# A change to a kernel

A Trainium2 kernel in raw Bass. Each change is traced through the code before it is run; then its result is given, and at the end why.

## The inputs

The reference program's inputs, by name, type and shape:

~~~text
x: float32 [16, 128, 512]
ctx_2048: float32 [16, 128, 512]
mask_Bx1xSxS2_ff0: float32 [16, 1, 128, 128]
L0_xattn_Wq: float32 [512, 512]
L0_xattn_bq: float32 [512]
L0_xattn_Wk: float32 [512, 128]
L0_xattn_bk: float32 [128]
L0_xattn_Wv: float32 [512, 128]
L0_xattn_bv: float32 [128]
L0_xattn_Wo: float32 [512, 512]
L0_xattn_bo: float32 [512]
L0_xattn_gamma: float32 [512]
L0_xattn_beta: float32 [512]
L1_xattn_ln1_scale: float32 [512]
L1_xattn_ln1_offset: float32 [512]
L1_xattn_wq1: float32 [512, 2048]
L1_xattn_bq1: float32 [2048]
L1_xattn_wk1: float32 [512, 2048]
L1_xattn_bk1: float32 [2048]
L1_xattn_wv1: float32 [512, 2048]
L1_xattn_bv1: float32 [2048]
L1_xattn_wo1: float32 [2048, 512]
L1_xattn_bo1: float32 [512]
L1_xattn_bias_k1: float32 [1, 1, 16, 128]
L1_xattn_bias_v1: float32 [1, 1, 16, 128]
L1_xattn_ln2_scale: float32 [512]
L1_xattn_ln2_offset: float32 [512]
L1_xattn_wq2: float32 [512, 2048]
L1_xattn_bq2: float32 [2048]
L1_xattn_wk2: float32 [512, 2048]
L1_xattn_bk2: float32 [2048]
L1_xattn_wv2: float32 [512, 2048]
L1_xattn_bv2: float32 [2048]
L1_xattn_wo2: float32 [2048, 512]
L1_xattn_bo2: float32 [512]
L1_xattn_bias_k2: float32 [1, 1, 16, 128]
L1_xattn_bias_v2: float32 [1, 1, 16, 128]
L1_xattn_ln_mlp_scale: float32 [512]
L1_xattn_ln_mlp_offset: float32 [512]
L1_xattn_w_fc1: float32 [512, 2048]
L1_xattn_b_fc1: float32 [2048]
L1_xattn_w_fc2: float32 [2048, 512]
L1_xattn_b_fc2: float32 [512]
~~~

## The kernel

This version passes the check below. Parts that the changes do not touch are left out, as marked.

~~~python
from contextlib import ExitStack
import concourse.bass as bass
from concourse import mybir
P = 128
F32 = mybir.dt.float32
F32R = mybir.dt.float32r
ALU = mybir.AluOpType
ACT = mybir.ActivationFunctionType
AXX = mybir.AxisListType.X
PASSES = ((0, 0), (0, 1), (1, 0))
D = 512
C = D // P
HALVES = 2
SEQ = 8
TB = 2
BT = SEQ // TB
BTOK = BT * P
NH0, HD0 = 32, 16
G0 = 2
UNITS0 = 2 * TB * G0
STEPS0 = UNITS0 * BT
ROWS0 = G0 * SEQ
KV0 = 8
OWN = 5
BUFS0 = 4
Q_AT = {0: 2, 3: 3, 8: 4, 12: 5, 16: 6, 20: 7}
SPLIT_AT = {0: (3, (0,)), 1: (3, (1,)), 2: (3, (2,)), 3: (3, (3,)), 4: (0, (0,)), 5: (0, (1,)), 6: (0, (2,)), 7: (0, (3,)),
            12: (2, (0,)), 13: (2, (1,)), 14: (2, (2,)), 15: (2, (3,)), 20: (1, (0, 1)), 21: (1, (2, 3)),
            22: (3, (0,)), 23: (3, (1,)), 24: (3, (2, 3)), 25: (0, (0,)), 26: (0, (1,)), 27: (0, (2,)), 28: (0, (3,))}
PIECES = sum(len(parts) for _, parts in SPLIT_AT.values())
BO_AT = {8: 0, 9: 1, 10: 2, 11: 3, 16: 4, 17: 5, 18: 6, 19: 7}
ROWS_AT = {9: (0, 0), 10: (0, 1), 11: (0, 2), 13: (0, 3), 17: (1, 0), 18: (1, 1), 19: (1, 2), 21: (1, 3),
           25: (2, 0), 26: (2, 1), 27: (2, 2), 28: (2, 3)}
LAYERS = 2
H1, K1 = 16, 128
G1 = H1 // 2
T1 = P + 1
NB1 = G1 * TB
FG = 8
Q_SLABS = G0 + LAYERS * G1 + FG // 2
V_SLABS = 1 + LAYERS * G1 + FG // 2
COL_BQ0, COL_BK0, COL_BV0, COL_EVEN, COL_ODD = 0, 4, 5, 6, 7
COL_FC1 = 8
COL_LAYER = 24
COL_BQ, COL_BK, COL_BIASK, COL_BIASV, COL_SCALE, COL_OFF = 0, 16, 32, 48, 64, 68
LAYER_COLS = 72
LAYERS_END = COL_LAYER + LAYERS * LAYER_COLS
COL_MLP_SCALE, COL_MLP_OFF = LAYERS_END + COL_SCALE, LAYERS_END + COL_OFF
COLS = COL_MLP_OFF + C
def build(nc, x, xT, cT, mask, wq, wk0, wk, wv0, wv, wo, vec, ident_in, gb_rows, bo_rows, bv_rows, biasv_rows, out):
    ctx = ExitStack()
    with ctx:
        def sb(name, shape, dt=F32):
            return ctx.enter_context(nc.sbuf_tensor(name, shape, dt))
        def sem(name):
            return ctx.enter_context(nc.semaphore(name))
        X = sb("X", [P, SEQ, D])
        at = (nc.sbuf_base + 31) // 32 * 32
        CT = sb("CT", [P, 2, C, SEQ * P], F32R)
        AT = sb("AT", [P, 2, C, SEQ * P], F32R)
        RAWS = [nc.alloc_sbuf_tensor_at(f"raw_{k}", [P, 2, C, SEQ * P], F32, offset=at + i * 8 * C * SEQ * P) for i, k in enumerate("cx")]
        W = sb("W", [P, 4, 2, 1024], F32R)
        RAW = sb("RAW", [P, 4, 1024])
        XN = sb("XN", [P, BT, D])
        HF = sb("HF", [P, 2, BTOK])
        BVR = sb("BVR", [P, 2048])
        BIASVR = sb("BIASVR", [P, 2048])
        BO = sb("BO", [P, D])
        VEC = sb("VEC", [P, COLS])
        BKM = sb("BKM", [P, 2])
        BQS = sb("BQS", [P, LAYERS * H1])
        IDENT = sb("IDENT", [P, P])
        BNS = sb("BNS", [P, BT, 6])
        MV = sb("MV", [P, BT, 2])
        RS = sb("RS", [P, BT])
        NT = sb("NT", [P, BT])
        NS = sb("NS", [P, BT])
        SD = sb("SD", [P, BT])
        MX = sb("MX", [P, BUFS0, 8])
        RC = sb("RC", [P, 2, 8])
        SUM = sb("SUM", [P, BT])
        SUM0 = sb("SUM0", [P, 2, 8])
        WARM = sb("WARM", [P, 2])
        ARENA = 61440
        at = (nc.sbuf_base + 127) // 128 * 128
        sb("arena", [P, ARENA // 4 + 24])
        def in_arena(name, shape, dt, offset):
            n = 4
            for s in shape[1:]:
                n *= s
            assert offset % 32 == 0 and offset + n <= ARENA, (name, offset, n)
            return nc.alloc_sbuf_tensor_at(name, shape, dt, offset=at + offset)
        KZ = in_arena("KZ", [P, 2, SEQ, 2, P], F32R, 0)
        VP = in_arena("VP", [P, SEQ, KV0, 32], F32, 16384)
        P0D = in_arena("P0D", [P, 1024], F32, 24576)
        Q0 = in_arena("Q0", [P, 2, 2, BTOK], F32R, 28672)
        CX0 = in_arena("CX0", [P, 3, 2, BTOK], F32R, 36864)
        KF = in_arena("KF", [P, TB, BTOK], F32, 36864)
        VT = P0D[:].rearrange("p (a n) -> p a n", a=TB)
        P0 = [XN[:, 0:2, :].rearrange("p a n -> p (a n)"), XN[:, 2:4, :].rearrange("p a n -> p (a n)"),
              HF[:].rearrange("p a n -> p (a n)"), P0D[:]]
        PTB = in_arena("PTB", [P, 2, 1024], F32, 49152)
        PT0 = [PTB[:, 0, :], PTB[:, 1, :]]
        ROWV = in_arena("ROWV", [P, 1024], F32, 57344)
        Q = in_arena("Q", [P, BTOK], F32, 0)
        K = in_arena("K", [P, 2, BT, 132], F32, 2048)
        V = in_arena("V", [P, 2, BT, 256], F32, 6272)
        PR = in_arena("PR", [P, BT, 132], F32, 14464)
        PT = in_arena("PT", [P, BTOK], F32, 16576)
        CX = in_arena("CX", [P, 2, 2, BTOK], F32R, 18624)
        HB = in_arena("HB", [P, 2, 2, 2, BTOK], F32R, 32768)
        PS = ctx.enter_context(nc.psum_tensor("PS", [P, 8, 512], F32))
        BA, BB, BC, BD, BS, BPT, BPV = 0, 1, 2, 3, 4, 6, 7
        B0 = BC
        BANKS_MLP = (BS, BS + 1, BPT, BPV)
        BANKS_NEXT, BANKS_WARM, BANKS_LAST = (BA, BS, BS + 1, BPT), (BPV, BD, BB, BA), (BA, BB, BS, BS + 1)
        BANKS_FIRST, BANKS_TURN = (BA, BB, BPV, BS), (BA, BC, BD, BB)
        LAST_ROWS = (BS, BA, BS + 1, BPT)
# ... lines 119 to 127 left out
        zeros_done = sem("zeros_done")
        w_piece = sem("w_piece")
        w_first = sem("w_first")
        out_done = sem("out_done")
        vt_ps, vt_ev, v0_ps, v0_ev, q0_ps, q0_hi, q0_lo = (sem(n) for n in ("vt_ps", "vt_ev", "v0_ps", "v0_ev", "q0_ps", "q0_hi", "q0_lo"))
        k0_ps, k0_hi, k0_lo = (sem(n) for n in ("k0_ps", "k0_hi", "k0_lo"))
        s0_ps, z0, max0, sub0, exp0, sum0, rc0, norm0 = (sem(n) for n in ("s0_ps", "z0", "max0", "sub0", "exp0", "sum0", "rc0", "norm0"))
        t0_ps, t0_ev, pv0_ps = (sem(n) for n in ("t0_ps", "t0_ev", "pv0_ps"))
        cx0_hi, cx0_lo, o0_ps = (sem(n) for n in ("cx0_hi", "cx0_lo", "o0_ps"))
        own_mid, own_done = sem("own_mid"), sem("own_done")
        ln_stats, ln_step, sd_done = sem("ln_stats"), sem("ln_step"), sem("sd_done")
        xn_done, tr_ps, f_done, at_hi, at_lo = (sem(n) for n in ("xn_done", "tr_ps", "f_done", "at_hi", "at_lo"))
        bo_tile, bo_added, vb_done = sem("bo_tile"), sem("bo_added"), sem("vb_done")
        q_ps, q_ev, k_ps, k_ev, v_ps, v_ev = (sem(n) for n in ("q_ps", "q_ev", "k_ps", "k_ev", "v_ps", "v_ev"))
        s_ps, max_done, exp_done, rc_done, norm_done = (sem(n) for n in ("s_ps", "max_done", "exp_done", "rc_done", "norm_done"))
        t_ps, t_ev, pv_ps, cx_hi, cx_lo, o_ps, xadd = (sem(n) for n in ("t_ps", "t_ev", "pv_ps", "cx_hi", "cx_lo", "o_ps", "xadd"))
        h_ps, gelu_done, h_hi, h_lo, m_ps, madd = (sem(n) for n in ("h_ps", "gelu_done", "h_hi", "h_lo", "m_ps", "madd"))
        waited = sem("waited")
        block = ctx.enter_context(nc.Block())
        def slab3(t, n):
            return t.rearrange("p (c n) -> p c n", n=n)
        def source(i, p, a):
            return (CT, AT)[i % 2][:, a, 2 * p:2 * p + 2, i // 2 * BTOK:(i // 2 + 1) * BTOK]
        def raw_source(i, p):
            return RAWS[i % 2][:, 1, 2 * p:2 * p + 2, i // 2 * BTOK:(i // 2 + 1) * BTOK]
        def down_bank(gp, m, t, tail):
            if tail:
                return BPT + t % 2
            return BC + (t if gp or m >= 2 else t % 2)
        def norm_index(hf, ly):
            return hf * (LAYERS + 1) + ly
        def jj0(u):
            return u // 4 * 2 + u % 2
        def tile0(s):
            return s // 8 % 2 * BT + s % 4
        def layer_cols(ly):
            return COL_LAYER + ly * LAYER_COLS
        def half_units(hf, ly):
            return (hf * LAYERS + ly) * NB1
        def x_count(hf, n):
            return n * BT + (hf + 1) * ROWS0
        def take_wait(eng):
            eng.sem_inc(waited, 1)
# ... lines 171 to 173 left out
            def load_src(hf, i):
                for p in range(2):
                    raw = half((cT, xT)[i % 2], hf)[:, i // 2].rearrange("a p c t -> (a p) c t")
                    sp.dma_start(raw_source(i, p), raw[:, 2 * p:2 * p + 2, :]).then_inc(ld_src[i][p], 16)
            def load_x(hf, tb):
                sp.dma_start(X[:, tb * BT:(tb + 1) * BT, :], half(x, hf)[:, tb * BT:(tb + 1) * BT].rearrange("a b p n -> p (a b) n")).then_inc(ld_x[tb], 16)
            def load_masks(hf):
                sp.dma_start(BIASVR[:, 0:SEQ * P].rearrange("p (b t) -> p b t", b=SEQ),
                             half(mask, hf).rearrange("a p b t -> (a p) b t")).then_inc(ld_masks, 16)
# ... lines 183 to 249 left out
            def store(hf, tb):
                sp.wait_ge(madd, (hf + 1) * FG * TB * BT - (TB - 1 - tb) * 2 * BT)
                sp.dma_start(half(out, hf)[:, tb * BT:(tb + 1) * BT].rearrange("a b p n -> p (a b) n"),
                             X[:, tb * BT:(tb + 1) * BT, :]).then_inc(out_done, 16)
# ... lines 254 to 280 left out
        def split(eng, hi_op, n, count, width=1024):
# ... lines 282 to 288 left out
        def _(pool):
            def copy_hi(out, in_):
                return nc.gpsimd.tensor_scalar(out, in_, 1.0, 0.0, ALU.mult, ALU.add)
            def psplit(n, count, width=1024):
                split(nc.gpsimd, copy_hi, n, count, width)
            def add_bo(tb):
                nc.gpsimd.tensor_tensor(X[:, tb * BT:(tb + 1) * BT, :], X[:, tb * BT:(tb + 1) * BT, :],
                                        BO[:].unsqueeze(1).to_broadcast([P, BT, D]), ALU.add).then_inc(bo_added, 1)
            def clear():
                nc.gpsimd.memset(VP[:], 0.0).then_inc(zeros_done, 1)
            def low(i, p):
                pool.wait_ge(src_hi[i], p + 1)
                nc.gpsimd.tensor_tensor(source(i, p, 1), raw_source(i, p), source(i, p, 0).bitcast(F32),
                                        ALU.subtract).then_inc(src_lo[i], 1)
            clear()
            psplit(1, 0, 512)
            pool.wait_ge(w_hi[0], 1)
            for j in range(2):
                cut = lambda t: t.rearrange("p (c n) -> p c n", n=256)[:, :, j * P:(j + 1) * P]
                nc.gpsimd.tensor_tensor(cut(W[:, 0, 1, :]), cut(RAW[:, 0, :]), cut(W[:, 0, 0, :].bitcast(F32)),
                                        ALU.subtract).then_inc((w_first, w_ready[0])[j], 1)
            pool.wait_ge(w_hi[2], 1)
            nc.gpsimd.tensor_tensor(W[:, 2, 1, 0:512], RAW[:, 2, 0:512], W[:, 2, 0, 0:512].bitcast(F32),
                                    ALU.subtract).then_inc(w_ready[2], 1)
            low(2, 0)
            low(2, 1)
            for hf in range(HALVES):
                nq, nv = hf * Q_SLABS, hf * V_SLABS
                def sub(s):
                    pool.wait_ge(max0, hf * STEPS0 + (s + 1))
                    z = P0[s % BUFS0].rearrange("p (h t) -> p h t", t=P)[:, OWN:KV0, :]
                    nc.gpsimd.tensor_tensor(z, z, MX[:, s % BUFS0, OWN:KV0].unsqueeze(2).to_broadcast([P, KV0 - OWN, P]),
                                            ALU.add).then_inc(sub0, 1)
                def norm(s):
                    pool.wait_ge(rc0, hf * STEPS0 + (s + 1))
                    z = P0[s % BUFS0].rearrange("p (h t) -> p h t", t=P)
                    nc.gpsimd.tensor_tensor(z, z, RC[:, s % 2, :].unsqueeze(2).to_broadcast([P, KV0, P]),
                                            ALU.mult).then_inc(norm0, 1)
                def pieces(n, parts, s):
                    count = (nv if n in (1, 2) else nq) + (0 if s < 4 else 1 if s < 25 else G0)
                    if parts[0] == 0:
                        pool.wait_ge(ld[n], count * 16 + 16)
                        if n == 0:
                            pool.wait_ge(q0_ps, hf * UNITS0 + (4 if s < 25 else UNITS0))
                        elif n == 1:
                            pool.wait_ge(k0_ps, (hf + 1) * TB)
                        elif n == 2:
                            pool.wait_ge(v0_ps, (hf + 1) * TB)
                        elif s > 4:
                            pool.wait_ge(o0_ps, hf * ROWS0 + 8)
                        elif hf:
                            pool.wait_ge(m_ps, hf * FG * TB * BT)
                    take_wait(pool)
                    for c in parts:
                        cols = slice(c * 256, (c + 1) * 256)
                        done = sum(len(p[1]) for k, p in SPLIT_AT.items() if k < s) + c - parts[0]
                        copy_hi(W[:, n, 0, cols], RAW[:, n, cols]).then_inc(w_piece, 1)
                        pool.wait_ge(w_piece, hf * PIECES + (done + 1))
                        ins = nc.gpsimd.tensor_tensor(W[:, n, 1, cols], RAW[:, n, cols], W[:, n, 0, cols].bitcast(F32), ALU.subtract)
                        if c == 3:
                            ins.then_inc(w_ready[n], 1)
                            pool.sem_inc(w_hi[n], 1)
                def add_bo_tile(t):
                    if t == 0:
                        pool.wait_ge(ld_bo, hf * 64 + 16)
                    if t % BT == 0:
                        pool.wait_ge(ld_x[t // BT], hf * 16 + 16)
                    nc.gpsimd.tensor_tensor(X[:, t, :], X[:, t, :], BO[:], ALU.add).then_inc(bo_tile, 1)
                def sub_rows(ly, part):
                    pool.wait_ge(ld_rows[part], (hf * LAYERS + ly) * 32 + 32)
                    rows = slice(part * 1024, (part + 1) * 1024)
                    nc.gpsimd.tensor_tensor(BVR[:, rows], BVR[:, rows], BIASVR[:, rows] if ly or part else ROWV[:],
                                            ALU.subtract).then_inc(vb_done, 1)
                sub(0)
                sub(1)
                norm(0)
                sub(2)
                for s in range(STEPS0):
                    if s + 1 < STEPS0:
                        norm(s + 1)
                    if s == STEPS0 - 2:
                        sub_rows(0, 0)
                    if s + 3 < STEPS0:
                        sub(s + 3)
                    if s in BO_AT:
                        add_bo_tile(BO_AT[s])
                    if s in SPLIT_AT:
                        n, parts = SPLIT_AT[s]
                        pieces(n, parts, s)
                def weights(n, h):
                    pool.wait_ge(rc_done, n * 2 + (h + 1))
                    nc.gpsimd.tensor_tensor(PR[:, :, 0:P], PR[:, :, 0:P],
                                            RC[:, 0, 0:BT].unsqueeze(2).to_broadcast([P, BT, P]),
                                            ALU.mult).then_inc(norm_done, 1)
                def add_layer_bo(ly, tb):
                    pool.wait_ge(ld_bo, (hf * 4 + ly) * 16 + 32)
                    pool.wait_ge(xn_done, norm_index(hf, ly) * TB + (tb + 1))
                    add_bo(tb)
                for ly in range(LAYERS):
# ... lines 388 to 442 left out
        def _(pe):
# ... lines 444 to 474 left out
            for hf in range(HALVES):
# ... lines 476 to 478 left out
                def k0(tb):
                    pe.wait_ge(w_ready[1], nv + 1)
                    if tb:
                        pe.wait_ge(v0_ev, (hf + 1) * TB)
                    elif hf:
                        pe.wait_ge(gelu_done, hf * FG * TB * 2)
                    w = W[:, 1, :, 0:C * P].rearrange("p a (c n) -> p a c n", n=P)
                    triple(PS[:, BB, :], lambda c, a: w[:, a, c, :],
                           lambda c, b: CT[:, b, c, tb * BTOK:(tb + 1) * BTOK], C, None, (2 * tb, hf)).then_inc(k0_ps, 1)
# ... lines 488 to 503 left out
                def q0(u, rows_done=0):
                    g, tb, j = u // 4, u // 2 % 2, u % 2
                    if hf == 0 and u == 0:
                        pe.wait_ge(w_first, 1)
                    else:
                        pe.wait_ge(w_ready[0], nq + (g + 1))
                    if u:
                        pe.wait_ge(q0_lo, u0 + u)
                    elif hf:
                        pe.wait_ge(gelu_done, hf * FG * TB * 2)
                    if rows_done:
                        pe.wait_ge(xadd, x0 + rows_done)
                    project(BA, 0, 256, j * P, AT, tb, q0_ps, None, (2 * tb + 1, hf) if j == 0 and u < 4 else None)
                def s0_(s):
                    u, b = s // 4, s % 4
                    pe.wait_ge(q0_lo, u0 + (u + 1))
                    pe.wait_ge(k0_lo, hf * TB + (tile0(s) // BT + 1))
                    if s:
                        pe.wait_ge(z0, s0 + s)
                    elif hf:
                        pe.wait_ge(madd, hf * FG * TB * BT - BT)
                    for k, (a, c) in enumerate(PASSES):
                        for i in range(4):
                            rows = slice(32 * i, 32 * i + 32)
                            ins = nc.tensor.matmul(PS[:, B0 + i, 0:256],
                                                   Q0[rows, u % 2, a, b * P:(b + 1) * P],
                                                   KZ[rows, c, tile0(s), :, :], start=(k == 0), stop=(k == 2))
                    ins.then_inc(s0_ps, 1)
                def t0(s):
                    pe.wait_ge(norm0, s0 + (s + 1))
                    if s:
                        pe.wait_ge(t0_ev, s0 + s)
                    elif hf:
                        pe.wait_ge(madd, hf * FG * TB * BT)
                    for h in range(KV0):
                        ins = nc.tensor.transpose(PS[:, BPT + h // 4, h % 4 * P:(h % 4 + 1) * P],
                                                  P0[s % BUFS0][:, h * P:(h + 1) * P], IDENT[:])
                    ins.then_inc(t0_ps, 1)
                def pv0(s):
                    u, b = s // 4, s % 4
                    pe.wait_ge(t0_ev, s0 + (s + 1))
                    if s == 0:
                        pe.wait_ge(k0_hi, (hf + 1) * TB)
                    elif b == 0:
                        pe.wait_ge(cx0_lo, u0 + u)
                    for e in range(2):
                        for j in range(4):
                            ins = nc.tensor.matmul(PS[32 * j:32 * j + 32, BB, b * P:(b + 1) * P], VP[:, tile0(s), 2 * j + e, :],
                                                   PT0[s % 2][:, (2 * j + e) * P:(2 * j + e + 1) * P],
                                                   start=(e == 0), stop=(e == 1))
                    ins.then_inc(pv0_ps, 1)
                def out0(s):
                    n, t = ROWS_AT[s]
                    pe.wait_ge(cx0_lo, u0 + (2 * n + 2))
                    pe.wait_ge(w_ready[3], nq + (n // 2 + 1))
                    pe.wait_ge(q0_lo, u0 + 2 + sum(k < s for k in Q_AT))
                    if n or t:
                        pe.wait_ge(xadd, x0 + (n * BT + t))
                    w = W[:, 3].rearrange("p a (h n) -> p a h n", n=D)
                    triple(PS[:, BA, :], lambda h, a: CX0[:, (2 * n + h) % 3, a, t * P:(t + 1) * P],
                           lambda h, b: w[:, b, h, :], 2).then_inc(o0_ps, 1)
                def last_rows0(t, h):
                    w = W[:, 3].rearrange("p a (h n) -> p a h n", n=D)
                    for i, (a, b) in enumerate(PASSES):
                        ins = nc.tensor.matmul(PS[:, LAST_ROWS[t], :], CX0[:, h, a, t * P:(t + 1) * P], w[:, b, h, :],
                                               start=(h == 0 and i == 0), stop=(h == 1 and i == len(PASSES) - 1))
                    return ins
                def keys(n, tb, h, slab, bank=BB):
                    pe.wait_ge(k_ev, n * 2 + h)
                    if h == 0:
                        pe.wait_ge(w_ready[1], slab + 1)
                    project(bank, 1, 256, h * P, CT, tb, k_ps)
# ... lines 576 to 580 left out
                def values(n, tb, slab, adds, parts=range(4)):
                    w = W[:, 2].rearrange("p a (c n) -> p a c n", n=256)
                    for p in parts:
                        i, b = p // 2, p % 2
                        if p == 0:
                            pe.wait_ge(w_ready[2], slab + 1)
                        if b == 0 and adds is not None:
                            pe.wait_ge(xadd, x_count(hf, n) + (i + adds))
                        t = (tb * BT + p) * P
                        ins = triple(PS[:, BC + i, b * 256:(b + 1) * 256], lambda c, a: CT[:, a, c, t:t + P],
                                     lambda c, b_: w[:, b_, c, :], C)
                        if b:
                            ins.then_inc(v_ps, 1)
# ... lines 594 to 612 left out
                for s in range(STEPS0):
                    t0(s)
                    if s == 0:
                        k0(1)
                    else:
                        pv0(s - 1)
                    if s + 4 < STEPS0:
                        s0_(s + 4)
                    if s in Q_AT:
                        q0(Q_AT[s], sum(k < s for k in ROWS_AT))
                    if s in ROWS_AT:
                        out0(s)
                    if s == STEPS0 - 4:
                        pe.wait_ge(z0, s0 + STEPS0)
                        keys(n1, 0, 0, w1, BS)
                    if s == STEPS0 - 3:
                        values(n1, 0, w1, None, (0, 1))
                    if s == STEPS0 - 2:
                        values(n1, 0, w1, None, (2, 3))
                    if s == STEPS0 - 1:
                        keys(n1, 0, 1, w1, BS + 1)
                pe.wait_ge(w_ready[3], nq + G0)
                last_rows0(0, 0)
                last_rows0(1, 0)
                pv0(STEPS0 - 1)
                pe.wait_ge(k_ev, n1 * 2 + 2)
                last_rows0(2, 0)
                last_rows0(3, 0)
                pe.wait_ge(cx0_lo, u0 + UNITS0)
                for t in range(BT):
                    last_rows0(t, 1).then_inc(o0_ps, 1)
                def norm_t(i, tb, banks, chunks=range(C)):
# ... lines 645 to 839 left out
        def _(act):
# ... lines 841 to 848 left out
            def warm(func):
                k = int(func == ACT.Gelu)
                nc.scalar.activation(WARM[:, k:k + 1], VEC[:, COL_EVEN:COL_EVEN + 1], func)
            def whi(n, count, done=None, width=1024):
# ... lines 853 to 855 left out
                take_wait(act)
                nc.scalar.activation(W[:, n, 0, 0:width], RAW[:, n, 0:width], ACT.Copy).then_inc(w_hi[n], 1)
            def high(hf, i):
                for p in range(2):
                    act.wait_ge(ld_src[i][p], hf * 16 + 16)
                    nc.scalar.activation(source(i, p, 0), raw_source(i, p), ACT.Copy).then_inc(src_hi[i], 1)
            for hf in range(HALVES):
                u0, s0 = hf * UNITS0, hf * STEPS0
                def kev0(tb):
                    act.wait_ge(k0_ps, hf * TB + (tb + 1))
                    nc.scalar.activation(KF[:, tb, :], PS[:, BB, :], ACT.Identity, bias=VEC[:, COL_BK0:COL_BK0 + 1])
                    for e in range(2):
                        ins = nc.scalar.activation(KZ[:, 0, tb * BT:(tb + 1) * BT, e, :], PS[:, BB, :].rearrange("p (b t) -> p b t", t=P),
                                                   ACT.Identity, bias=BKM[:, e:e + 1], scale=VEC[:, COL_EVEN + e:COL_EVEN + e + 1])
                    ins.then_inc(k0_hi, 1)
                def vtev0(tb):
                    act.wait_ge(vt_ps, hf * TB + (tb + 1))
                    nc.scalar.activation(VT[:, tb, :], PS[:, BB, :], ACT.Copy).then_inc(vt_ev, 1)
                def qev0(u):
                    act.wait_ge(q0_ps, u0 + (u + 1))
                    jj = jj0(u)
                    nc.scalar.activation(Q0[:, u % 2, 0, :], PS[:, BA, :], ACT.Identity, bias=VEC[:, COL_BQ0 + jj:COL_BQ0 + jj + 1]).then_inc(q0_hi, 1)
                def vev0(tb):
                    if tb == 0:
# ... lines 880 to 886 left out
                def e0(s):
                    act.wait_ge(max0, s0 + (s + 1))
                    if s >= 2:
                        act.wait_ge(rc0, s0 + (s - 1))
                    for h in range(OWN):
                        nc.scalar.activation(P0[s % BUFS0][:, h * P:(h + 1) * P], P0[s % BUFS0][:, h * P:(h + 1) * P], ACT.Exp,
                                             bias=MX[:, s % BUFS0, h:h + 1], accum_out=SUM0[:, s % 2, h:h + 1])
                    act.wait_ge(sub0, s0 + (s + 1))
                    nc.scalar.activation(P0[s % BUFS0][:, OWN * P:KV0 * P], P0[s % BUFS0][:, OWN * P:KV0 * P], ACT.Exp).then_inc(exp0, 1)
                def cxhi0(u):
                    act.wait_ge(pv0_ps, s0 + (u * 4 + 4))
                    if u == 0:
                        act.wait_ge(k0_lo, (hf + 1) * TB)
                    if u >= 3:
                        act.wait_ge(o0_ps, hf * ROWS0 + (u - 1) // 2 * 4)
                    nc.scalar.activation(CX0[:, u % 3, 0, :], PS[:, BB, :], ACT.Identity,
                                         bias=VEC[:, COL_BV0:COL_BV0 + 1]).then_inc(cx0_hi, 1)
                def root(r):
                    act.wait_ge(ln_step, r * 6 + 2)
                    take_wait(act)
                    nc.scalar.activation(SD[:], NT[:], ACT.Sqrt, scale=-2.0).then_inc(sd_done, 1)
                def first_keys(h, bank):
                    act.wait_ge(k_ps, half_units(hf, 0) * 2 + (h + 1))
                    nc.scalar.activation(K[:, h, :, P:T1], VEC[:, COL_LAYER + COL_BIASK + h:COL_LAYER + COL_BIASK + h + 1].unsqueeze(1).to_broadcast([P, BT, 1]), ACT.Copy)
                    nc.scalar.activation(K[:, h, :, 0:P], PS[:, bank, :].rearrange("p (b t) -> p b t", t=P), ACT.Identity,
                                         bias=VEC[:, COL_LAYER + COL_BK + h:COL_LAYER + COL_BK + h + 1]).then_inc(k_ev, 1)
                if hf == 0:
                    high(0, 0)
# ... lines 915 to 937 left out
                for s in range(STEPS0):
                    if s - 1 in Q_AT:
                        qev0(Q_AT[s - 1])
                    act.wait_ge(t0_ps, s0 + (s + 1))
                    nc.scalar.activation(PT0[s % 2].rearrange("p (a n) -> p a n", a=2), PS[:, BPT:BPT + 2, :],
                                         ACT.Copy).then_inc(t0_ev, 1)
                    if s == 0:
                        kev0(1)
                    if s % 4 == 0 and s:
                        cxhi0(s // 4 - 1)
                    if s + 3 < STEPS0:
                        e0(s + 3)
                    if s == STEPS0 - 4:
                        first_keys(0, BS)
                    if s == 30:
                        root(hf * 8)
                first_keys(1, BS + 1)
                cxhi0(UNITS0 - 1)
                root(hf * 8 + 1)
                def norm_high(ly, tb, banks, chunks=range(C)):
                    t, cols = norm_index(hf, ly) * TB + tb, layer_cols(ly)
                    for c in chunks:
                        act.wait_ge(tr_ps, t * C + (c + 1))
                        for dst, done in ((AT[:, 0, c, tb * BTOK:(tb + 1) * BTOK], at_hi), (PS[:, banks[c], :], f_done)):
                            nc.scalar.activation(dst, PS[:, banks[c], :], ACT.Identity, bias=VEC[:, cols + COL_OFF + c:cols + COL_OFF + c + 1],
                                                 scale=VEC[:, cols + COL_SCALE + c:cols + COL_SCALE + c + 1]).then_inc(done, 1)
                for ly in range(LAYERS):
                    b0 = half_units(hf, ly)
                    cols = layer_cols(ly)
                    def qev(n, h, head, ly=ly):
                        act.wait_ge(q_ps, n * 2 + (h + 1))
                        take_wait(act)
                        nc.scalar.activation(Q[:], PS[:, BA, :], ACT.Identity,
                                             bias=BQS[:, bass.ds(ly * H1 + head, 1)], scale=K1 ** -0.5).then_inc(q_ev, 1)
                    def exps(n, h):
                        act.wait_ge(max_done, n * 2 + (h + 1))
# ... lines 974 to 977 left out
                    def turned(n, h):
                        act.wait_ge(t_ps, n * 2 + (h + 1))
                        nc.scalar.activation(PT[:], PS[:, BPT, :], ACT.Copy).then_inc(t_ev, 1)
# ... lines 981 to 1096 left out
        def _(dve):
            V_ = nc.vector
            dve.wait_ge(const_done, 3)
            def vsplit(n, count, width=1024):
                split(V_, V_.tensor_copy, n, count, width)
# ... lines 1102 to 1111 left out
            def add_rows(bank, tile, filled, count, done):
                dve.wait_ge(filled, count)
                V_.tensor_tensor(X[:, tile, :], PS[:, bank, :], X[:, tile, :], ALU.add).then_inc(done, 1)
# ... lines 1115 to 1120 left out
            for hf in range(HALVES):
# ... lines 1122 to 1131 left out
                def qlo0(u):
                    jj = jj0(u)
                    dve.wait_ge(q0_hi, u0 + (u + 1))
                    V_.scalar_tensor_tensor(Q0[:, u % 2, 1, :], PS[:, BA, :], VEC[:, COL_BQ0 + jj:COL_BQ0 + jj + 1],
                                            Q0[:, u % 2, 0, :].bitcast(F32), ALU.add, ALU.subtract).then_inc(q0_lo, 1)
                def soft0(s):
                    tile = tile0(s)
                    dve.wait_ge(s0_ps, s0 + (s + 1))
                    if s >= BUFS0:
                        dve.wait_ge(t0_ps, s0 + (s - BUFS0 + 1))
                    V_.tensor_tensor(P0[s % BUFS0].rearrange("p (i e t) -> p i e t", e=2, t=P),
                                     PS[:, B0:B0 + 4, 0:256].rearrange("p i (e t) -> p i e t", t=P),
                                     BIASVR[:, tile * P:(tile + 1) * P].unsqueeze(1).unsqueeze(1).to_broadcast([P, 4, 2, P]),
                                     ALU.add).then_inc(z0, 1)
                    dve.wait_ge(z0, s0 + (s + 1))
                    V_.tensor_reduce(MX[:, s % BUFS0, :], P0[s % BUFS0].rearrange("p (h t) -> p h t", t=P),
                                     AXX, ALU.max, negate=True).then_inc(max0, 1)
                def rec0(s):
                    dve.wait_ge(exp0, s0 + (s + 1))
                    V_.tensor_reduce(SUM0[:, s % 2, OWN:KV0], P0[s % BUFS0].rearrange("p (h t) -> p h t", t=P)[:, OWN:KV0, :],
                                     AXX, ALU.add).then_inc(sum0, 1)
                    if s >= 2:
                        dve.wait_ge(norm0, s0 + (s - 1))
                    dve.wait_ge(sum0, s0 + (s + 1))
                    V_.reciprocal(RC[:, s % 2, :], SUM0[:, s % 2, :]).then_inc(rc0, 1)
                def cxlo0(u):
                    dve.wait_ge(cx0_hi, u0 + (u + 1))
                    V_.scalar_tensor_tensor(CX0[:, u % 3, 1, :], PS[:, BB, :], VEC[:, COL_BV0:COL_BV0 + 1],
                                            CX0[:, u % 3, 0, :].bitcast(F32), ALU.add, ALU.subtract).then_inc(cx0_lo, 1)
                def add0(n, t, bank):
                    add_rows(bank, n % 2 * BT + t, o0_ps, o0 + (n * BT + t + 1), xadd)
                def stats(tb, tiles, added):
                    for i, b in enumerate(tiles):
                        dve.wait_ge(xadd, added + i)
                        V_.bn_stats(BNS[:, b, :], X[:, tb * BT + b, :]).then_inc(ln_stats, 1)
                def step(r, k, ins):
                    ins.then_inc(ln_step, 1)
                    dve.wait_ge(ln_step, r * 6 + k)
                def variances(r, eps):
                    dve.wait_ge(ln_stats, r * BT + BT)
                    take_wait(dve)
                    for b in range(BT):
                        ins = V_.bn_aggr(MV[:, b, :], BNS[:, b, :])
                    step(r, 1, ins)
                    V_.tensor_scalar(NT[:], MV[:, :, 1], eps, -0.5, ALU.add, ALU.mult).then_inc(ln_step, 1)
                def roots(r):
                    dve.wait_ge(sd_done, r + 1)
                    step(r, 3, V_.reciprocal(RS[:], SD[:]))
                    step(r, 4, V_.tensor_tensor(NT[:], NT[:], RS[:], ALU.mult))
                    step(r, 5, V_.tensor_tensor(NS[:], NT[:], RS[:], ALU.mult))
                    step(r, 6, V_.scalar_tensor_tensor(RS[:], NS[:], 1.5, RS[:], ALU.add, ALU.mult))
                def scales(r, eps):
                    variances(r, eps)
                    roots(r)
                def own(tb, part, tiles=range(BT)):
                    if part:
                        dve.wait_ge(own_mid, hf * TB + (tb + 1))
                    for b in tiles:
                        t = X[:, tb * BT + b, :]
                        if part:
                            ins = V_.scalar_tensor_tensor(t, t, RS[:, b:b + 1], BIASVR[:, 3 * D:4 * D], ALU.mult, ALU.add)
                        else:
                            ins = V_.scalar_tensor_tensor(t, t, MV[:, b, 0:1], BIASVR[:, 2 * D:3 * D], ALU.subtract, ALU.mult)
                    if b == BT - 1:
                        ins.then_inc((own_mid, own_done)[part], 1)
                def own_stats(tb, tiles=range(BT)):
                    dve.wait_ge(own_done, hf * TB + (tb + 1))
                    for b in tiles:
                        V_.bn_stats(BNS[:, b, :], X[:, tb * BT + b, :]).then_inc(ln_stats, 1)
# ... lines 1201 to 1236 left out
                    low(0, 3)
                x0 = hf * (ROWS0 + LAYERS * NB1 * BT)
                for s in range(STEPS0):
                    if s + 1 < STEPS0:
                        rec0(s + 1)
                    if s % 4 == 1 and s > 1:
                        cxlo0(s // 4 - 1)
                    if s - 2 in Q_AT:
                        qlo0(Q_AT[s - 2])
                    if s + 3 < STEPS0:
                        soft0(s + 3)
                    if s == 0:
                        klo0(1)
                    if s - 1 in ROWS_AT:
                        n, t = ROWS_AT[s - 1]
                        if n < 2:
                            dve.wait_ge(bo_tile, hf * SEQ + (n * BT + t + 1))
                        add0(n, t, BA)
                    if s == 29:
                        stats(0, range(BT), x0 + 9)
                        variances(hf * 8, 1e-6)
                    if s == 30:
                        roots(hf * 8)
                        own(0, 0)
                n1, i1 = half_units(hf, 0), norm_index(hf, 0)
                def first_values(parts=range(2)):
                    for i in parts:
                        dve.wait_ge(v_ps, n1 * 2 + (i + 1))
                        dve.wait_ge(vb_done, hf * LAYERS * 2 + 1)
                        V_.tensor_tensor(V[:, 0, 2 * i:2 * i + 2, :], PS[:, BC + i, :].rearrange("p (b d) -> p b d", d=256),
                                         BVR[:, 0:256].unsqueeze(1).to_broadcast([P, 2, 256]), ALU.add).then_inc(v_ev, 1)
                own(0, 1)
                first_values()
                own_stats(0, range(2))
                cxlo0(UNITS0 - 1)
                own_stats(0, range(2, BT))
                scales(hf * 8 + 1, 1e-5)
                for t in range(BT):
                    add0(3, t, LAST_ROWS[t])
                dve.wait_ge(t0_ps, s0 + STEPS0 - 2)
                apply(0)
                stats(1, range(BT), x0 + ROWS0 - BT + 1)
# ... lines 1279 to 1285 left out
                def top(n, h):
                    dve.wait_ge(s_ps, n * 2 + (h + 1))
                    V_.tensor_reduce(MX[:, 0, 0:BT].rearrange("p (a b) -> p a b", a=2),
                                     PS[:, BS:BS + 2, :].rearrange("p a (b t) -> p a b t", b=2)[:, :, :, 0:T1],
                                     AXX, ALU.max, negate=True).then_inc(max_done, 1)
                def inverse(n, h):
                    dve.wait_ge(exp_done, n * 2 + (h + 1))
                    V_.reciprocal(RC[:, 0, 0:BT], SUM[:]).then_inc(rc_done, 1)
# ... lines 1294 to 1478 left out
def _slabs(np, w, n):
    k, cols = w.shape
    return w.reshape(k // P, P, cols // n, n).transpose(2, 1, 0, 3).reshape(cols // n, P, k // P * n)
def _row_slabs(np, w):
    return w.reshape(-1, 2, P, D).transpose(0, 2, 1, 3).reshape(-1, P, 2 * D)
# ... lines 1484 to 1487 left out
    w1, w2 = _slabs(np, a["L1_xattn_w_fc1"], 256), _row_slabs(np, a["L1_xattn_w_fc2"])
# ... lines 1489 to 1516 left out
def kernel(**inputs):
# ... lines 1518 to 1523 left out
    for name, a in laid.items():
        a = np.ascontiguousarray(a)
        arrays[f"in_{name}"] = a
        args.append(nc.dram_tensor(f"in_{name}", a.shape, mybir.dt.from_np(a.dtype), kind="ExternalInput").ap())
    args.append(nc.dram_tensor("out_0", (HALVES, SEQ, P, D), F32, kind="ExternalOutput").ap())
# ... lines 1529 to 1532 left out
~~~

## The check

Each version is built for the chip and then run in the instruction-level simulator with its race detector on. The run must end, and the outputs must be finite and agree with the reference within bounds. A version can fail by a data race, a semaphore race, a deadlock, NaN or inf, wrong values, a read of memory that it has not written, or a refusal by the build. The simulator fills memory that was never written with NaN and refuses most reads of bytes that still belong to an earlier tile.

## Change 1, to the kernel above

~~~diff
--- before.py
+++ after.py
@@ -25,12 +25,12 @@
 BUFS0 = 4
 Q_AT = {0: 2, 3: 3, 8: 4, 12: 5, 16: 6, 20: 7}
 SPLIT_AT = {0: (3, (0,)), 1: (3, (1,)), 2: (3, (2,)), 3: (3, (3,)), 4: (0, (0,)), 5: (0, (1,)), 6: (0, (2,)), 7: (0, (3,)),
-            12: (2, (0,)), 13: (2, (1,)), 14: (2, (2,)), 15: (2, (3,)), 20: (1, (0, 1)), 21: (1, (2, 3)),
-            22: (3, (0,)), 23: (3, (1,)), 24: (3, (2, 3)), 25: (0, (0,)), 26: (0, (1,)), 27: (0, (2,)), 28: (0, (3,))}
+            12: (2, (0,)), 13: (2, (1,)), 14: (2, (2,)), 15: (2, (3,)), 20: (1, (0,)), 21: (1, (1,)), 22: (1, (2,)), 23: (1, (3,)),
+            24: (3, (0, 1)), 25: (3, (2, 3)), 26: (0, (0,)), 27: (0, (1,)), 28: (0, (2,)), 29: (0, (3,))}
 PIECES = sum(len(parts) for _, parts in SPLIT_AT.values())
 BO_AT = {8: 0, 9: 1, 10: 2, 11: 3, 16: 4, 17: 5, 18: 6, 19: 7}
-ROWS_AT = {9: (0, 0), 10: (0, 1), 11: (0, 2), 13: (0, 3), 17: (1, 0), 18: (1, 1), 19: (1, 2), 21: (1, 3),
-           25: (2, 0), 26: (2, 1), 27: (2, 2), 28: (2, 3)}
+ROWS_AT = {10: (0, 0), 11: (0, 1), 13: (0, 2), 14: (0, 3), 18: (1, 0), 19: (1, 1), 21: (1, 2), 22: (1, 3),
+           26: (2, 0), 27: (2, 1), 28: (2, 2), 29: (2, 3)}
 LAYERS = 2
 H1, K1 = 16, 128
 G1 = H1 // 2
@@ -95,11 +95,14 @@
         P0D = in_arena("P0D", [P, 1024], F32, 24576)
         Q0 = in_arena("Q0", [P, 2, 2, BTOK], F32R, 28672)
         CX0 = in_arena("CX0", [P, 3, 2, BTOK], F32R, 36864)
+        CXF = in_arena("CXF", [P, 3, 2, BTOK], F32, 36864)
         KF = in_arena("KF", [P, TB, BTOK], F32, 36864)
         VT = P0D[:].rearrange("p (a n) -> p a n", a=TB)
         P0 = [XN[:, 0:2, :].rearrange("p a n -> p (a n)"), XN[:, 2:4, :].rearrange("p a n -> p (a n)"),
               HF[:].rearrange("p a n -> p (a n)"), P0D[:]]
         PTB = in_arena("PTB", [P, 2, 1024], F32, 49152)
+        HS = BVR[:, 1024:1024 + (KV0 - OWN) * P].rearrange("p (s h t) -> p s h t", s=2, t=P // 2)
+        RC0 = BVR[:, 1536:2048].rearrange("p (s n) -> p s n", n=P)
         PT0 = [PTB[:, 0, :], PTB[:, 1, :]]
         ROWV = in_arena("ROWV", [P, 1024], F32, 57344)
         Q = in_arena("Q", [P, BTOK], F32, 0)
@@ -131,8 +134,9 @@
         out_done = sem("out_done")
         vt_ps, vt_ev, v0_ps, v0_ev, q0_ps, q0_hi, q0_lo = (sem(n) for n in ("vt_ps", "vt_ev", "v0_ps", "v0_ev", "q0_ps", "q0_hi", "q0_lo"))
         k0_ps, k0_hi, k0_lo = (sem(n) for n in ("k0_ps", "k0_hi", "k0_lo"))
-        s0_ps, z0, max0, sub0, exp0, sum0, rc0, norm0 = (sem(n) for n in ("s0_ps", "z0", "max0", "sub0", "exp0", "sum0", "rc0", "norm0"))
+        s0_ps, z0, max0, sub0, exp0, sum0, rc0, half0 = (sem(n) for n in ("s0_ps", "z0", "max0", "sub0", "exp0", "sum0", "rc0", "half0"))
         t0_ps, t0_ev, pv0_ps = (sem(n) for n in ("t0_ps", "t0_ev", "pv0_ps"))
+        rt_ps, cx0_raw, cx0_n = sem("rt_ps"), sem("cx0_raw"), sem("cx0_n")
         cx0_hi, cx0_lo, o0_ps = (sem(n) for n in ("cx0_hi", "cx0_lo", "o0_ps"))
         own_mid, own_done = sem("own_mid"), sem("own_done")
         ln_stats, ln_step, sd_done = sem("ln_stats"), sem("ln_step"), sem("sd_done")
@@ -319,17 +323,24 @@
                     z = P0[s % BUFS0].rearrange("p (h t) -> p h t", t=P)[:, OWN:KV0, :]
                     nc.gpsimd.tensor_tensor(z, z, MX[:, s % BUFS0, OWN:KV0].unsqueeze(2).to_broadcast([P, KV0 - OWN, P]),
                                             ALU.add).then_inc(sub0, 1)
-                def norm(s):
-                    pool.wait_ge(rc0, hf * STEPS0 + (s + 1))
-                    z = P0[s % BUFS0].rearrange("p (h t) -> p h t", t=P)
-                    nc.gpsimd.tensor_tensor(z, z, RC[:, s % 2, :].unsqueeze(2).to_broadcast([P, KV0, P]),
-                                            ALU.mult).then_inc(norm0, 1)
+                def half(s):
+                    pool.wait_ge(exp0, hf * STEPS0 + (s + 1))
+                    if s >= 2:
+                        pool.wait_ge(rc0, hf * STEPS0 + (s - 1))
+                    z = P0[s % BUFS0].rearrange("p (h t) -> p h t", t=P)[:, OWN:KV0, :]
+                    nc.gpsimd.tensor_tensor(HS[:, s % 2, :, :], z[:, :, 0:P // 2], z[:, :, P // 2:P], ALU.add).then_inc(half0, 1)
+                def context(u):
+                    pool.wait_ge(cx0_n, hf * UNITS0 + (u + 1))
+                    copy_hi(CX0[:, u % 3, 0, :], CXF[:, u % 3, 1, :]).then_inc(cx0_hi, 1)
+                    pool.wait_ge(cx0_hi, hf * UNITS0 + (u + 1))
+                    nc.gpsimd.tensor_tensor(CX0[:, u % 3, 1, :], CXF[:, u % 3, 1, :], CX0[:, u % 3, 0, :].bitcast(F32),
+                                            ALU.subtract).then_inc(cx0_lo, 1)
                 def pieces(n, parts, s):
-                    count = (nv if n in (1, 2) else nq) + (0 if s < 4 else 1 if s < 25 else G0)
+                    count = (nv if n in (1, 2) else nq) + (0 if s < 4 else 1 if s < 26 else G0)
                     if parts[0] == 0:
                         pool.wait_ge(ld[n], count * 16 + 16)
                         if n == 0:
-                            pool.wait_ge(q0_ps, hf * UNITS0 + (4 if s < 25 else UNITS0))
+                            pool.wait_ge(q0_ps, hf * UNITS0 + (4 if s < 26 else UNITS0))
                         elif n == 1:
                             pool.wait_ge(k0_ps, (hf + 1) * TB)
                         elif n == 2:
@@ -361,15 +372,17 @@
                                             ALU.subtract).then_inc(vb_done, 1)
                 sub(0)
                 sub(1)
-                norm(0)
+                half(0)
                 sub(2)
                 for s in range(STEPS0):
                     if s + 1 < STEPS0:
-                        norm(s + 1)
+                        half(s + 1)
                     if s == STEPS0 - 2:
                         sub_rows(0, 0)
                     if s + 3 < STEPS0:
                         sub(s + 3)
+                    if s % 4 == 1 and s > 1:
+                        context(s // 4 - 1)
                     if s in BO_AT:
                         add_bo_tile(BO_AT[s])
                     if s in SPLIT_AT:
@@ -530,7 +543,7 @@
                                                    KZ[rows, c, tile0(s), :, :], start=(k == 0), stop=(k == 2))
                     ins.then_inc(s0_ps, 1)
                 def t0(s):
-                    pe.wait_ge(norm0, s0 + (s + 1))
+                    pe.wait_ge(exp0, s0 + (s + 1))
                     if s:
                         pe.wait_ge(t0_ev, s0 + s)
                     elif hf:
@@ -545,13 +558,17 @@
                     if s == 0:
                         pe.wait_ge(k0_hi, (hf + 1) * TB)
                     elif b == 0:
-                        pe.wait_ge(cx0_lo, u0 + u)
+                        pe.wait_ge(cx0_raw, u0 + u)
                     for e in range(2):
                         for j in range(4):
                             ins = nc.tensor.matmul(PS[32 * j:32 * j + 32, BB, b * P:(b + 1) * P], VP[:, tile0(s), 2 * j + e, :],
                                                    PT0[s % 2][:, (2 * j + e) * P:(2 * j + e + 1) * P],
                                                    start=(e == 0), stop=(e == 1))
                     ins.then_inc(pv0_ps, 1)
+                def rt0(s, bank, col):
+                    pe.wait_ge(rc0, s0 + (s + 1))
+                    nc.tensor.transpose(PS[:, bank, col:col + P], RC0[:, s % 4, :],
+                                        IDENT[:]).then_inc(rt_ps, 1)
                 def out0(s):
                     n, t = ROWS_AT[s]
                     pe.wait_ge(cx0_lo, u0 + (2 * n + 2))
@@ -616,25 +633,33 @@
                         k0(1)
                     else:
                         pv0(s - 1)
+                    if s and s <= STEPS0 - 4:
+                        pe.wait_ge(z0, s0 + (s + 4))
+                        if s % 4 == 1 and s > 1:
+                            pe.wait_ge(cx0_n, u0 + s // 4)
+                        rt0(s - 1, B0 + (s - 1) % 4, 256)
                     if s + 4 < STEPS0:
                         s0_(s + 4)
                     if s in Q_AT:
                         q0(Q_AT[s], sum(k < s for k in ROWS_AT))
                     if s in ROWS_AT:
                         out0(s)
-                    if s == STEPS0 - 4:
-                        pe.wait_ge(z0, s0 + STEPS0)
+                    if s == STEPS0 - 3:
+                        pe.wait_ge(cx0_n, u0 + UNITS0 - 1)
                         keys(n1, 0, 0, w1, BS)
-                    if s == STEPS0 - 3:
+                    if s == STEPS0 - 2:
                         values(n1, 0, w1, None, (0, 1))
-                    if s == STEPS0 - 2:
+                    if s == STEPS0 - 1:
                         values(n1, 0, w1, None, (2, 3))
-                    if s == STEPS0 - 1:
-                        keys(n1, 0, 1, w1, BS + 1)
+                keys(n1, 0, 1, w1, BS + 1)
                 pe.wait_ge(w_ready[3], nq + G0)
+                pe.wait_ge(cx0_lo, u0 + UNITS0 - 1)
                 last_rows0(0, 0)
+                pe.wait_ge(xadd, x0 + 3 * BT)
                 last_rows0(1, 0)
                 pv0(STEPS0 - 1)
+                for t in range(BT):
+                    rt0(STEPS0 - BT + t, BPV, t * P)
                 pe.wait_ge(k_ev, n1 * 2 + 2)
                 last_rows0(2, 0)
                 last_rows0(3, 0)
@@ -870,7 +895,7 @@
                     ins.then_inc(k0_hi, 1)
                 def vtev0(tb):
                     act.wait_ge(vt_ps, hf * TB + (tb + 1))
-                    nc.scalar.activation(VT[:, tb, :], PS[:, BB, :], ACT.Copy).then_inc(vt_ev, 1)
+                    nc.scalar.activation(VT[:, tb, :], PS[:, BB, :], ACT.Identity, bias=VEC[:, COL_BV0:COL_BV0 + 1]).then_inc(vt_ev, 1)
                 def qev0(u):
                     act.wait_ge(q0_ps, u0 + (u + 1))
                     jj = jj0(u)
@@ -893,14 +918,13 @@
                                              bias=MX[:, s % BUFS0, h:h + 1], accum_out=SUM0[:, s % 2, h:h + 1])
                     act.wait_ge(sub0, s0 + (s + 1))
                     nc.scalar.activation(P0[s % BUFS0][:, OWN * P:KV0 * P], P0[s % BUFS0][:, OWN * P:KV0 * P], ACT.Exp).then_inc(exp0, 1)
-                def cxhi0(u):
+                def cxraw0(u):
                     act.wait_ge(pv0_ps, s0 + (u * 4 + 4))
                     if u == 0:
                         act.wait_ge(k0_lo, (hf + 1) * TB)
                     if u >= 3:
                         act.wait_ge(o0_ps, hf * ROWS0 + (u - 1) // 2 * 4)
-                    nc.scalar.activation(CX0[:, u % 3, 0, :], PS[:, BB, :], ACT.Identity,
-                                         bias=VEC[:, COL_BV0:COL_BV0 + 1]).then_inc(cx0_hi, 1)
+                    nc.scalar.activation(CXF[:, u % 3, 1, :], PS[:, BB, :], ACT.Copy).then_inc(cx0_raw, 1)
                 def root(r):
                     act.wait_ge(ln_step, r * 6 + 2)
                     take_wait(act)
@@ -944,15 +968,17 @@
                     if s == 0:
                         kev0(1)
                     if s % 4 == 0 and s:
-                        cxhi0(s // 4 - 1)
+                        cxraw0(s // 4 - 1)
                     if s + 3 < STEPS0:
                         e0(s + 3)
-                    if s == STEPS0 - 4:
+                    if s == STEPS0 - 3:
                         first_keys(0, BS)
-                    if s == 30:
+                    if s == 31:
                         root(hf * 8)
                 first_keys(1, BS + 1)
-                cxhi0(UNITS0 - 1)
+                cxraw0(UNITS0 - 1)
+                act.wait_ge(cx0_n, u0 + UNITS0)
+                nc.scalar.activation(CX0[:, (UNITS0 - 1) % 3, 0, :], CXF[:, (UNITS0 - 1) % 3, 1, :], ACT.Copy).then_inc(cx0_hi, 1)
                 root(hf * 8 + 1)
                 def norm_high(ly, tb, banks, chunks=range(C)):
                     t, cols = norm_index(hf, ly) * TB + tb, layer_cols(ly)
@@ -1148,16 +1174,27 @@
                                      AXX, ALU.max, negate=True).then_inc(max0, 1)
                 def rec0(s):
                     dve.wait_ge(exp0, s0 + (s + 1))
-                    V_.tensor_reduce(SUM0[:, s % 2, OWN:KV0], P0[s % BUFS0].rearrange("p (h t) -> p h t", t=P)[:, OWN:KV0, :],
-                                     AXX, ALU.add).then_inc(sum0, 1)
-                    if s >= 2:
-                        dve.wait_ge(norm0, s0 + (s - 1))
+                    dve.wait_ge(half0, s0 + (s + 1))
+                    V_.tensor_reduce(SUM0[:, s % 2, OWN:KV0], HS[:, s % 2, :, :], AXX, ALU.add).then_inc(sum0, 1)
+                    if s >= 4:
+                        dve.wait_ge(rt_ps, s0 + (s - 3))
                     dve.wait_ge(sum0, s0 + (s + 1))
-                    V_.reciprocal(RC[:, s % 2, :], SUM0[:, s % 2, :]).then_inc(rc0, 1)
-                def cxlo0(u):
-                    dve.wait_ge(cx0_hi, u0 + (u + 1))
-                    V_.scalar_tensor_tensor(CX0[:, u % 3, 1, :], PS[:, BB, :], VEC[:, COL_BV0:COL_BV0 + 1],
-                                            CX0[:, u % 3, 0, :].bitcast(F32), ALU.add, ALU.subtract).then_inc(cx0_lo, 1)
+                    V_.reciprocal(RC0[:, s % 4, :].rearrange("p (h d) -> p h d", d=HD0),
+                                  SUM0[:, s % 2, :].unsqueeze(2).to_broadcast([P, KV0, HD0])).then_inc(rc0, 1)
+                def cxnorm0(u):
+                    dve.wait_ge(cx0_raw, u0 + (u + 1))
+                    if u < UNITS0 - 2:
+                        dve.wait_ge(s0_ps, s0 + (4 * u + 9))
+                    else:
+                        dve.wait_ge(rt_ps, s0 + (4 * u + 4))
+                    rt = PS[:, B0:B0 + 4, 256:256 + P] if u < UNITS0 - 1 else PS[:, BPV, :].rearrange("p (b t) -> p b t", t=P)
+                    cx = CXF[:, u % 3, 1, :].rearrange("p (b t) -> p b t", t=P)
+                    V_.tensor_tensor(cx, rt, cx, ALU.mult).then_inc(cx0_n, 1)
+                def last_cxlo0():
+                    u = UNITS0 - 1
+                    dve.wait_ge(cx0_hi, u0 + UNITS0)
+                    V_.tensor_tensor(CX0[:, u % 3, 1, :], CXF[:, u % 3, 1, :], CX0[:, u % 3, 0, :].bitcast(F32),
+                                     ALU.subtract).then_inc(cx0_lo, 1)
                 def add0(n, t, bank):
                     add_rows(bank, n % 2 * BT + t, o0_ps, o0 + (n * BT + t + 1), xadd)
                 def stats(tb, tiles, added):
@@ -1240,7 +1277,7 @@
                     if s + 1 < STEPS0:
                         rec0(s + 1)
                     if s % 4 == 1 and s > 1:
-                        cxlo0(s // 4 - 1)
+                        cxnorm0(s // 4 - 1)
                     if s - 2 in Q_AT:
                         qlo0(Q_AT[s - 2])
                     if s + 3 < STEPS0:
@@ -1252,10 +1289,10 @@
                         if n < 2:
                             dve.wait_ge(bo_tile, hf * SEQ + (n * BT + t + 1))
                         add0(n, t, BA)
-                    if s == 29:
+                    if s == 30:
                         stats(0, range(BT), x0 + 9)
                         variances(hf * 8, 1e-6)
-                    if s == 30:
+                    if s == 31:
                         roots(hf * 8)
                         own(0, 0)
                 n1, i1 = half_units(hf, 0), norm_index(hf, 0)
@@ -1267,9 +1304,11 @@
                                          BVR[:, 0:256].unsqueeze(1).to_broadcast([P, 2, 256]), ALU.add).then_inc(v_ev, 1)
                 own(0, 1)
                 first_values()
-                own_stats(0, range(2))
-                cxlo0(UNITS0 - 1)
-                own_stats(0, range(2, BT))
+                own_stats(0, range(1))
+                cxnorm0(UNITS0 - 1)
+                own_stats(0, range(1, 3))
+                last_cxlo0()
+                own_stats(0, range(3, BT))
                 scales(hf * 8 + 1, 1e-5)
                 for t in range(BT):
                     add0(3, t, LAST_ROWS[t])
~~~

### Trace

1. Hunks in order.
   - Tables: SPLIT_AT retimes slab pieces for W slots 1, 3 and 0; ROWS_AT moves each row one or two steps later.
   - Views: CXF aliases CX0. HS is BVR[:, 1024:1408] and RC0 is BVR[:, 1536:2048].
   - Semaphores: norm0 becomes half0; rt_ps, cx0_raw and cx0_n are new.
   - Pool: norm is replaced by half; context(u) is added; the thresholds of pieces move from 25 to 26.
   - PE: t0 waits on exp0, pv0 waits on cx0_raw, rt0 is added (banks B0..B0+3 columns 256:384, at the end BPV), keys and values come one step later, and last_rows0 gains waits.
   - ACT: bv0 moves into vtev0; cxhi0 becomes cxraw0; the last high part is written here.
   - DVE: rec0 reads HS and writes RC0; cxnorm0 and last_cxlo0 are added; stats, roots and own_stats are shifted.

2. Tables. STEPS0 = 2·2·2·4 = 32 and UNITS0 = 8. The slot 1 pieces at 20..23 end at c == 3, so w_ready[1] gets its one increment before keys at s = 29. Slot 3 at s = 24 takes `1 if s < 26`, and waits o0_ps 8, reached by the row at s = 22. Slot 0 at 26..29 takes G0 and waits all eight q0_ps, the last at s = 20. `done` is computed from the table, so w_piece still agrees.

3. Views. CXF is 3·2·512·4 = 12288 bytes, 36864 to 49152, exactly CX0. HS needs 2·3·64 = 384 columns and RC0 needs 4·128 = 512; they do not meet each other, nor the 0:1024 columns that `sub_rows(0, 0)` writes.

4. Does a DMA into BVR 1024:2048 collide with HS or RC0? `sub_rows` for part 1 subtracts BIASVR[:, 1024:2048], and `own` reads those columns as its two rows, so that BIASVR row can only arrive after own. The BVR load itself is in load_rows and its relatives, which are left out. This closes only as far as printed lines go; it remains the main uncertainty.

5. HS and SUM0 reuse. half(s) waits exp0 s+1 and, from s = 2, rc0 s-1, so the reduce of step s-2 is over. rec0(s) waits half0 s+1. For P0, soft0(4) on DVE follows rec0(2), which waited half0 3, so half(0) has read slot 0; t0_ps 1 covers PE. In the middle, soft0(17) follows rec0(15), hence half(13). With norm gone, no engine writes P0 after exp0, so t0's new wait suffices.

6. RC0 slots. rec0(4) waits rt_ps 1, rec0(31) waits rt_ps 28. The loop issues rt0(0..27) at s = 1..28, so 28 is reached before the tail. rt0 waits rc0 s+1. RC0 repeats each head's reciprocal 16 times; its transpose places it on partition 16h+d, while pv0 puts head 2j+e on 32j with padded VP, also 16h+d provided VP's hidden layout keeps that order. Values agree, and adding bv0 to V before normalised weights equals adding it afterwards. VEC's load wait on ACT before vtev0 is in left-out lines.

7. Can rt0 and DVE meet in banks 2..5? At s = 1 rt0(0) waits z0 5, so soft0(4) has left the banks; soft0(5) needs s0_ps 6, issued later on PE. The Trainium skill's PSUM page states that matmuls complete in program order and that a first matmul clears bits, not data, so a later s0_ keeps columns 256:384. At s = 5 DVE's cxnorm0(0) waits s0_ps 9, so rt0(3) and s0_(8) are complete; PE waits z0 9 and `cx0_n` 1 before rt0(4). At s = 25, cxnorm0(5) waits s0_ps 29, issued at s = 24. For u = 6 the wait is rt_ps 28; PE then waits cx0_n 7 before keys writes BS = 4, and values in banks 2 and 3 follow. No collision.

8. BB and CX0 reuse. pv0(4) waits cx0_raw 1, and only ACT's cxraw0 now reads the finished context there. cxraw0(3) reuses slot 0 after o0_ps 4, cxraw0(5) reuses slot 2 after o0_ps 8, and cxraw0(7) reuses slot 1 after 12. In context the order is cx0_n, high, own wait on cx0_hi, low in place. The KF overlap keeps its k0_lo wait at u == 0.

9. Does the new chain deadlock? At s = 10, out0 waits cx0_lo 2: context(1) runs at Pool s = 9, after sub(12), which needs soft0(12); that needs s0_(12), issued at PE s = 8. At s = 13 out0 needs q0_lo 6, from DVE s = 14; DVE s = 13 has no row to add, because 12 is not in ROWS_AT. At s = 21 q0_lo 8 comes at DVE s = 22, and 20 is likewise absent. At s = 26 out0 waits context(5) and the slot 3 pieces at Pool s = 25, whose own waits are already met. First ACT key copy at s = 29 waits keys, which waits cxnorm0(6), fed by cxraw0(6) at ACT s = 28.

10. Tail. keys(…,1) waits the first k_ev, so BS is free before last_rows0(0). xadd x0+12 frees BA: row 29 is added at DVE s = 30. pv0(31) waits t0_ev 32, so BPV is free for rt0(28..31). ACT's cxraw0(7), DVE's cxnorm0(7) on rt_ps 32, ACT's high, DVE's low follow in sequence, with no return to root before scales. own_stats covers tiles 0, 1..2 and 3.

11. Can two engines' increments of cx0_hi be confused? Pool makes the first seven, ACT the eighth. ACT's needs cx0_n 8, which needs rt_ps 32; PE issues those transposes after `pe.wait_ge(cx0_lo, u0 + UNITS0 - 1)`, which only Pool's context(6) can meet. That low part itself follows Pool's seventh cx0_hi. cx0_lo is ordered the same way, DVE's eighth after ACT's. In the second half the counts start at 8. The suspicion closes.

12. Operands. cxnorm0 has one PSUM and one SBUF input, within the skill's limit of one PSUM tensor for VectorE. Pool's half and context touch only SBUF. The Pool function named half is seen only inside that engine's body; no printed Pool line calls the helper of that name.

13. Forecast: no printed line yields a fault. The riskiest printed access is rt0 sharing score banks with DVE; it is closed by `pe.wait_ge(z0, s0 + (s + 4))` with the cx0_n wait. The residual risk is the unseen load into BVR's upper half. A pass is expected.

Verdict before the run: it passes the check (chance of passing: 73 in 100).

### Result

The version passed the check.

## Why change 1 passed

A near version failed with a data race:

~~~text
RaceCondition: Single-core race (core 0)
READ(CX0_55) without proper synchronization with prior op WRITE(CX0_55) which is Pool instruction #143, but this READ is only synchronized with Pool instructions through #142.
Prior Instruction I-716 :  PL TensorScalarPtr wait:S[cx0_n]>=7 out=[dt.float32r@CX0_55_set:[[3072, 128], [1, 512]]] in=[dt.float32@CXF_56_set+512:[[3072, 128], [1, 512]], 1, 0] op0=AluOpType.mult reverse0=False op1=AluOpType.add reverse1=False apply_transpose=False is_tensor_scalar_addr=False is_scalar_tensor_tensor=False is_tensor_tensor_scan=False negate_second_output=False  update:S[cx0_hi]++1
[cut]
~~~

From that version to this one:

~~~diff
--- before.py
+++ after.py
@@ -654,4 +654,5 @@
                 keys(n1, 0, 1, w1, BS + 1)
                 pe.wait_ge(w_ready[3], nq + G0)
+                pe.wait_ge(cx0_lo, u0 + UNITS0 - 1)
                 last_rows0(0, 0)
                 pe.wait_ge(xadd, x0 + 3 * BT)
~~~

The version holds because PE takes `pe.wait_ge(cx0_lo, u0 + UNITS0 - 1)` before `last_rows0(0, 0)`. That call reads `CX0[:, h, a, ...]` with `h` = 0. Slot 0 was last written by `context(6)` on Pool (6 % 3 = 0), both high and low part.

In the kernel before the change, `pv0(28)` (`b == 0`, `u` = 7) waited for `cx0_lo` at `u0 + 7`, so PE already had that proof. Change 1 turns this wait into `pe.wait_ge(cx0_raw, u0 + u)`, which shows only that ACT copied the raw context. PE's `cx0_n` wait for 7 shows only that DVE normalised it. `w_ready[3]` ends with the pieces at `s` = 25, before `context(6)` at Pool `s` = 29.

The near version differs by that one line. Its message names the Pool write I-716, waiting `cx0_n` >= 7 and incrementing `cx0_hi`: the `copy_hi` of `context(6)` in the first half. The reader is not named; likely it is the first matmul of `last_rows0(0, 0)`. The deciding rule comes from the code and the message: a PE read of `CX0` must follow a wait that can be met only after the last write of those bytes, directly or through another engine. A run on the chip is not run.

The trace in hindsight. The forecast was right, but no step tested the access that the near version breaks. 

Step 10 tests `last_rows0(0, 0)` for its banks only, and step 8 follows slot reuse without asking what else the replaced `cx0_lo` wait of `pv0` protected. Step 11 quotes the decisive wait and gives `context(6)` as its source, but uses it for the order of the `cx0_hi` and `cx0_lo` increments. Step 13 names the score banks as the riskiest access.

Recounted and sound: 28 transposes before the tail, `cx0_n` 7, `xadd` x0+12.

Steps 4, 6 and 12 rested on left-out loads, the layout and `apply`; the pass settles those doubts for the simulator only.

To carry over. When a change moves the final write of a buffer to another engine and swaps a wait for an earlier stage's semaphore, list every later read on the waiting engine that the old wait also covered, and find for each a wait on the new last writer.
